# A change to a kernel

A Trainium2 kernel in raw Bass. Each change is traced through the code before it is run; then its result is given, and at the end why.

## The inputs

From the reference program:

~~~python
kernel_name = 'mk_sandwich_d1_jaxref_r4_68d77b'
~~~

The reference program's inputs, by name, type and shape:

~~~text
L0_attn_x: float32 [2, 4096, 256]
L0_attn_W_in: float32 [256, 1024]
L0_attn_conv_w: float32 [512, 1, 4]
L0_attn_conv_b: float32 [512]
L0_attn_W_xproj: float32 [512, 48]
L0_attn_W_dt: float32 [16, 512]
L0_attn_b_dt: float32 [512]
L0_attn_A_log: float32 [512, 16]
L0_attn_D_skip: float32 [512]
L0_attn_W_out: float32 [512, 256]
L0_ffn_router: float32 [256, 8]
L0_ffn_experts_gate: float32 [8, 256, 128]
L0_ffn_experts_up: float32 [8, 256, 128]
L0_ffn_experts_down: float32 [8, 128, 256]
L0_ffn_shared_gate: float32 [256, 256]
L0_ffn_shared_up: float32 [256, 256]
L0_ffn_shared_down: float32 [256, 256]
~~~

## The kernel

This version passes the check below. Parts that the changes do not touch are left out, as marked.

~~~python
from contextlib import ExitStack
import concourse.bass as bass
from concourse import mybir
class Stage:
    def __init__(self, sem, per):
        self.sem, self.per = sem, per
    def at(self, chunk, k=None):
        value = chunk * self.per + (self.per if k is None else k)
        return max(value, 0)
def mamba_moe_kernel(nc, x, w_in, conv_w, conv_b, w_xproj, w_dt, b_dt, a_log, d_skip, w_out,
                     router, e_gate, e_up, e_down, s_gate, s_up, s_down, out):
    f32 = mybir.dt.float32
    ALU, ACT, X = mybir.AluOpType, mybir.ActivationFunctionType, mybir.AxisListType.X
    P = 128
    BATCH, LENGTH, DM = x.shape
    DI, TAPS = conv_w.shape[0], conv_w.shape[2]
    NS = a_log.shape[1]
    RANK = w_dt.shape[0]
    E = router.shape[1]
    T = 512
    NT = T // P
    KM = DM // P
    J = DI // P
    SH = s_gate.shape[1] // P
    F = SH + E
    CHUNKS = BATCH * LENGTH // T
    EPS = 1e-5
    ROW_B, ROW_DT, ROW_C, ROW_K = 0, 32, 64, 96
    XD_ROWS = ROW_C + NS
    HTS = 2
    DAS = 2
    HS = 3
    with ExitStack() as ctx:
# ... lines 34 to 37 left out
        def stage(name, per):
            return Stage(ctx.enter_context(nc.semaphore(name)), per)
        WIN = sb("w_in_sb", [P, KM, 2 * DI])
        WG = sb("w_gate_sb", [P, KM, F, P])
        WU = sb("w_up_sb", [P, KM, F, P])
        WD = sb("w_down_sb", [P, F, DM])
        WO = sb("w_out_sb", [P, J, DM])
        WX = sb("w_xproj_sb", [P, J, XD_ROWS])
# ... lines 46 to 51 left out
        ANEG = sb("a_neg", [P, J, NS])
# ... lines 53 to 55 left out
        IDN = sb("ident", [P, P])
        RANKS = sb("ranks", [P, E])
        XA = sb("xa", [P, NT, DM])
        XT = sb("x_t", [P, KM, T])
        HALO = sb("halo", [P, BATCH, J, TAPS - 1])
        HEAD = sb("head", [P, J, TAPS - 1])
        HEAD1, HEAD2 = sb("head1", [P, J, 2]), sb("head2", [P, J, 1])
        U = sb("u", [P, 2, J, T])
        YD = sb("y_d", [P, J, T])
        SZ = sb("silu_z", [P, 2, J, T])
# ... lines 66 to 73 left out
        YT = sb("y_t", [P, NT, DI])
        XR = sb("xr", [P, 2, NT, DM])
        X1T = sb("x1_t", [P, KM, T])
        TG = sb("silu_gate", [P, 2, T])
        UP_HF = sb("up_hidden", [P, 4, T])
        UP, HF = UP_HF[:, 0:2, :], UP_HF[:, 2:4, :]
        YB = UP_HF
        CB = sb("coef_rows", [P, 2, T])
        XN, YN = (t[:, :, :].rearrange("p j t -> p (j t)").rearrange("p (a d) -> p a d", a=NT) for t in (UP, TG))
# ... lines 83 to 89 left out
        RM = sb("r_mask", [P, NT, E])
        COEF = sb("coef", [P, NT, E])
        B_ROWS = nc.dram_tensor("b_rows_hbm", [2, NS, T], f32).ap()
        K_ROWS = nc.dram_tensor("coef_rows_hbm", [2, E, T], f32).ap()
        HT = [ps(f"ht{i}") for i in range(HTS)]
        DN = [ps("dn0"), ps("dn1")]
        RP, RQ, RL = (DN[0][:, 64 + 32 * i:64 + 32 * i + NT * E].rearrange("p (a e) -> p a e", a=NT)
# ... lines 97 to 99 left out
        const_ld, xa_ld = stage("const_ld", 0), stage("xa_ld", 16)
        xr_ld, out_st = stage("xr_ld", 16), stage("out_st", 16)
        bb_ld = [stage(f"bb{i}_ld", 16 * NS // 2) for i in range(2)]
        cb_ld = [stage(f"cb{i}_ld", 16 * E // 2) for i in range(2)]
        b_out, k_out = stage("b_out", 16), stage("k_out", 16)
        zeroed, ident_made, consts = stage("zeroed", 0), stage("ident_made", 0), stage("consts", 0)
        a_exp, ffn_ld = stage("a_exp", 0), stage("ffn_ld", 0)
        ht_full = stage("ht_full", NT * NS)
        full = {w: stage(f"{w}_full", n) for w, n in dict(
            yd=J, xt=KM, xin=J, z=J, x1t=KM, gt=F, up=F, cf=1, xd=1, ct=1, dl=J).items()}
        o_full, rt_full = stage("o_full", NT), stage("rt_full", 1)
        down = stage("down", F)
        ex = stage("ex", NS * J)
        yd, y_first, y_last, xt = stage("yd", J), stage("y_first", NT), stage("y_last", NT), stage("xt", KM)
        rstd = {w: stage(f"rstd_{w}_s", 2) for w in ("xa", "o", "x1", "y")}
        softplus = stage("softplus", J)
        halo = stage("halo_s", J)
        x1t, tg, up = stage("x1t_s", KM), stage("tg_s", F), stage("up_s", F)
        rex, cff = stage("rex", 1), stage("cff", 1)
# ... lines 119 to 125 stand in the diff
        resid = {"o": stage("resid_o", NT)}
        y_gate = stage("y_gate", J)
        conv, conv_last = stage("conv", (J - 1) * TAPS), stage("conv_last", TAPS)
        u_s, sz = stage("u_s", J), stage("sz", J)
        z_raw = stage("z_raw", 2)
        RT_STEPS = 18
        rt = stage("rt", RT_STEPS)
        bu = stage("bu", 2 * NS)
        hf = stage("hf", SH + 2 * E)
        du = stage("du", J)
        head = stage("head_s", 6)
# ... lines 137 to 140 left out
        SLOTS = NS * NT
        XIN_PE, TAP0_ACT, CONV = (3, 4, 7, 8), (4, 5, 8, 8), (6, 7, 10, 10)
        POOL_J, POOL_CONV = J - 1, 13
        YD_PE, YD_DVE, Y_GATE, OUT_PE = (1, 4), (3, 3, 5, 5), 4, (5, 5, 6, 6)
        Y_POOL = 8
        O_STATS, X1_STATS, X1T_PE = 8, 9, 10
        PAIR_AT = (12, 22, 32, 42, 50)
        ROUTER_PE, ROUTE_DVE, ROUTE_EXP = 14, (16, 18, 19), 16
        XD_PE, CF_PE, CT_PE = 18, 20, 48
        DL_PE, DL_ACT = (28, 29, 38, 39), (30, 30, 40, 40)
        XA_STATS, XA_MEAN, XA_RSTD, XA_NORM, XT_PE, XT_ACT = (16, 16, 26, 36), 42, 47, 50, 61, 62
        DU_POOL = (58, 58, 60, 60)
# ... lines 153 to 159 stand in the diff
        def yd_bank(j):
            return RING[j] if j < 2 else DN[j - 2]
        def z_bank(j):
            return DN[j] if j < 2 else ring_bank("z", j)
        def added(c, q):
# ... lines 165 to 183 left out
        RING_USE = [("yd", -1, j, j) for j in range(2)] + [("xin", 1, j, j % 2) for j in range(J)]
# ... lines 185 to 188 left out
        ring_free = {"yd": (yd, 1), "xt": (xt, 1), "xin": (conv, TAPS), "z": (sz, 1),
# ... lines 190 to 193 left out
        def ring_bank(what, k):
            return RING[RING_USE[ring_place(what, k)][3]]
        def ring_user_before(s, lo, what, k):
            at = ring_place(what, k)
            back, bank = 0, RING_USE[at][3]
            while lo - back >= -2:
                at -= 1
# ... lines 201 to 207 stand in the diff
                    return freed.sem, freed.at(s - back + part, per * (kb + 1))
            return xt.sem, 0
        def run(body):
            for s in range(-2, CHUNKS + 2):
                body(s, s, s % 2)
        def parts(lo):
            return exists(lo), exists(lo - 1), exists(lo + 1)
        def exists(chunk):
            return 0 <= chunk < CHUNKS
        def tokens(dram, batch, index):
            return dram[batch, bass.ds(index * T, T), :].rearrange("(a p) d -> p a d", p=P)
        block = ctx.enter_context(nc.Block())
        @block.sync
        def _(sp):
            loads = [
                (WIN[:, :, :], w_in.rearrange("(k p) c -> p k c", p=P)),
# ... lines 224 to 227 left out
                (ANEG[:, :, :], a_log.rearrange("(j p) n -> p j n", p=P)),
# ... lines 229 to 241 left out
            sp.dma_start(XA[:, :, :], tokens(x, 0, 0)).then_inc(xa_ld.sem, 16)
            with nc.allow_non_contiguous_dma(reason="512 values each"):
                for dst, src in loads:
                    sp.dma_start(dst, src).then_inc(const_ld.sem, 16)
            sp.wait_ge(zeroed.sem, 1)
            wx = w_xproj.rearrange("(j p) c -> p j c", p=P)
            for row, col in ((ROW_B, RANK), (ROW_DT, 0), (ROW_C, RANK + NS)):
                width = RANK if row == ROW_DT else NS
                sp.dma_start(WX[:, :, row:row + width], wx[:, :, col:col + width])\
                  .then_inc(const_ld.sem, 16)
            with nc.allow_non_contiguous_dma(reason="a router row has 8 values"):
                for dst, src in ffn_loads:
                    sp.dma_start(dst, src).then_inc(ffn_ld.sem, 16)
            def b_store(c, r):
                sp.wait_ge(xd.sem, xd.at(c))
                sp.dma_start(B_ROWS[r, :, :], XD[ROW_B:ROW_B + NS, r, :]).then_inc(b_out.sem, 16)
            def b_row(c, r, n):
                if n < 2:
                    if n == 0:
                        sp.wait_ge(b_out.sem, b_out.at(c))
                    sp.wait_ge(bu.sem, bu.at(c - 1, 2 * (n + NS - 2) + 2))
                else:
                    sp.wait_ge(bu.sem, bu.at(c, 2 * (n - 2) + 2))
                sp.dma_start(BB[:, n % 2, :], over_partitions(B_ROWS[r, n:n + 1, :]))\
                  .then_inc(bb_ld[n % 2].sem, 16)
            def coef_row(c, rc, e):
                if e == 0:
                    sp.wait_ge(cff.sem, cff.at(c))
                    sp.dma_start(K_ROWS[rc, :, :], XD[ROW_K:ROW_K + E, rc, :]).then_inc(k_out.sem, 16)
                    sp.wait_ge(k_out.sem, k_out.at(c))
                if e >= 2:
                    sp.wait_ge(hf.sem, hf.at(c, hf_done(SH + e - 2)))
                sp.dma_start(CB[:, e % 2, :], over_partitions(K_ROWS[rc, e:e + 1, :]))\
# ... lines 275 to 277 left out
            def body(s, lo, r, half):
                with_scan, ffn, prep = parts(lo)
                for t in range(SLOTS):
                    n = t // NT
                    if t % NT == 0:
                        if with_scan and n + 2 < NS:
                            b_row(s, r, n + 2)
                        if prep and n + 2 >= NS:
                            b_row(s + 1, 1 - r, n + 2 - NS)
                    if lo + 2 > 0 and exists(lo + 2) and t == 2:
# ... lines 288 to 294 stand in the diff
                    if ffn and t == 4:
                        again, stored = tokens(x, 1 - r, half + r - 1), out_st.at(s - 3)
                        sp.wait_ge(out_st.sem, stored)
                        sp.dma_start(XR[:, (s - 1) % 2, :, :], again)\
# ... lines 299 to 301 left out
                    for e in range(2, E):
                        if ffn and t == hf_slot(SH + e - 2) + 1:
                            coef_row(s - 1, 1 - r, e)
                    if prep and t == XD_PE + 2:
# ... lines 306 to 321 stand in the diff
                    for q in ADDS.get(t + 1, ()):
                        if with_scan:
                            transpose_state(s, q)
                    for q in LAST_Q.get(t, ()):
# ... lines 326 to 329 left out
                    if prep:
                        prep_part(s, lo, 1 - r, t)
                    if exists(lo + 2) and t == XT_PE:
                        x_t(s, lo)
            def x_t(s, lo):
                pe.wait_ge(norm["xa"].sem, norm["xa"].at(s + 2))
                for k in range(KM):
                    pe.wait_ge(*ring_user_before(s, lo, "xt", k))
                    for a in range(NT):
                        last = nc.tensor.transpose(ring_bank("xt", k)[:, a * P:(a + 1) * P],
                                                   XA[:, a, k * P:(k + 1) * P], IDN[:, :])
                    last.then_inc(full["xt"].sem, 1)
            def x_in(s, lo, j):
# ... lines 343 to 345 left out
                for k in range(KM):
                    last = nc.tensor.matmul(ring_bank("xin", j)[:, :], WIN[:, k, j * P:(j + 1) * P],
                                            XT[:, k, :], start=(k == 0), stop=(k == KM - 1))
                last.then_inc(full["xin"].sem, 1)
            def transpose_state(c, q):
# ... lines 351 to 353 left out
                before, p = (c, q - HTS) if q >= HTS else (c - 1, q - HTS + SLOTS)
                pe.wait_ge(*added(before, p))
                for j in range(J):
                    last = nc.tensor.transpose(HT[q % HTS][:, j * P:(j + 1) * P],
                                               H[:, (NS * c + n) % HS, j, a * P:(a + 1) * P], IDN[:, :])
                last.then_inc(ht_full.sem, 1)
            def transpose_y(s, lo, j):
# ... lines 361 to 363 left out
                else:
                    pe.wait_ge(norm["y"].sem, norm["y"].at(s - 2))
                for a in range(NT):
                    nc.tensor.matmul(yd_bank(j)[:, a * P:(a + 1) * P], YT[:, a, j * P:(j + 1) * P], IDN[:, :],
                                     start=(a == 0), stop=False, is_transpose=True, skip_group_check=True)
            def transpose_last(s, a, js):
                pe.wait_ge(*added(s - 1, SLOTS - NT + a))
                for j in js:
                    step = nc.tensor.matmul(yd_bank(j)[:, a * P:(a + 1) * P], YB[:, a, j * P:(j + 1) * P], IDN[:, :],
# ... lines 373 to 376 left out
            def project_out(c, j):
                pe.wait_ge(y_gate.sem, y_gate.at(c, j + 1))
                if j == 0:
                    pe.wait_ge(yd.sem, yd.at(c))
                    pe.wait_ge(norm["y"].sem, norm["y"].at(c - 1))
                for a in range(NT):
                    last = nc.tensor.matmul(DN[a // 2][:, (a % 2) * DM:(a % 2 + 1) * DM],
# ... lines 384 to 386 left out
                    if j == J - 1:
                        last.then_inc(o_full.sem, 1)
            def ffn_part(s, lo, t):
                c = s - 1
                for half in range(2):
                    if t == YD_PE[half]:
                        for j in (2 * half, 2 * half + 1):
                            transpose_y(s, lo, j)
                        for a in range(NT):
                            transpose_last(s, a, (2 * half, 2 * half + 1))
# ... lines 397 to 399 left out
                if t == X1T_PE:
                    if exists(lo + 1):
                        pe.wait_ge(z_raw.sem, z_raw.at(s + 1))
                    for a in range(NT):
                        pe.wait_ge(norm["x1"].sem, norm["x1"].at(c, a + 1))
                        for k in range(KM):
                            last = nc.tensor.transpose(DN[k][:, a * P:(a + 1) * P],
                                                       XN[:, a, k * P:(k + 1) * P], IDN[:, :])
                            if a == NT - 1:
                                last.then_inc(full["x1t"].sem, 1)
                if t == ROUTER_PE:
                    pe.wait_ge(x1t.sem, x1t.at(c))
                    for a in range(NT):
                        for k in range(KM):
                            last = nc.tensor.matmul(DN[0][:, a * E:(a + 1) * E],
                                                    X1T[:, k, a * P:(a + 1) * P], WR[:, k, :],
                                                    start=(k == 0), stop=(k == KM - 1))
                    last.then_inc(rt_full.sem, 1)
                for f in range(F):
                    if t == gate_slot(f):
# ... lines 420 to 422 left out
                        bank = ring_bank("gt", f)
                        for k in range(KM):
                            last = nc.tensor.matmul(bank[:, :], WG[:, k, f, :], X1T[:, k, :],
                                                    start=(k == 0), stop=(k == KM - 1))
                        last.then_inc(full["gt"].sem, 1)
                    if t == up_slot(f):
                        pe.wait_ge(*ring_user_before(s, lo, "up", f))
                        bank = ring_bank("up", f)
                        for k in range(KM):
                            last = nc.tensor.matmul(bank[:, :], WU[:, k, f, :], X1T[:, k, :],
                                                    start=(k == 0), stop=(k == KM - 1))
                        last.then_inc(full["up"].sem, 1)
                    if t == down_slot(f):
                        down_part(c, f)
                if t == CF_PE:
                    pe.wait_ge(rt.sem, rt.at(c))
                    pe.wait_ge(*ring_user_before(s, lo, "cf", 0))
                    bank = ring_bank("cf", 0)
                    for a in range(NT):
                        last = nc.tensor.matmul(bank[0:E, a * P:(a + 1) * P], COEF[:, a, :],
                                                IDN[:, :], start=True, stop=True)
                    last.then_inc(full["cf"].sem, 1)
            def down_part(c, f):
# ... lines 446 to 448 left out
                for a in range(NT):
                    last = nc.tensor.matmul(DN[a // 2][:, (a % 2) * DM:(a % 2 + 1) * DM],
# ... lines 451 to 453 left out
                last.then_inc(down.sem, 1)
            def prep_part(s, lo, o, t):
                c = s + 1
                for j in range(J):
# ... lines 458 to 470 stand in the diff
                    pe.wait_ge(*ring_user_before(s, lo, "xd", 0))
                    for j in range(J):
                        pe.wait_ge(u_s.sem, u_s.at(c, j + 1))
                        last = nc.tensor.matmul(ring_bank("xd", 0)[0:XD_ROWS, :], WX[:, j, :], U[:, o, j, :],
                                                start=(j == 0), stop=(j == J - 1))
                    last.then_inc(full["xd"].sem, 1)
                for j in range(J):
                    if t == DL_PE[j]:
# ... lines 479 to 481 left out
                        nc.tensor.matmul(ring_bank("dl", j)[:, :],
# ... lines 483 to 485 left out
                if t == CT_PE:
                    pe.wait_ge(xd.sem, xd.at(c))
                    pe.wait_ge(*ring_user_before(s, lo, "ct", 0))
                    for a in range(NT):
                        last = nc.tensor.matmul(ring_bank("ct", 0)[:, a * NS:(a + 1) * NS],
                                                XD[ROW_C:ROW_C + NS, o, a * P:(a + 1) * P],
                                                IDN[ROW_C:ROW_C + NS, ROW_C:ROW_C + NS],
                                                start=True, stop=True)
                    last.then_inc(full["ct"].sem, 1)
# ... lines 495 to 503 stand in the diff
                    act.wait_ge(scan.sem, scan.at(s - 1, NS * J - DAS + i + 1))
                else:
                    act.wait_ge(scan.sem, scan.at(s, i - DAS + 1))
                if n == 0:
                    act.wait_ge(softplus.sem, softplus.at(s, j + 1))
                nc.scalar.activation(DA[i % DAS][:, :], DL[:, r, j, :], ACT.Exp,
                                     scale=ANEG[:, j, n:n + 1]).then_inc(ex.sem, 1)
            def first_state(s, r, a):
# ... lines 512 to 514 left out
                nc.scalar.activation(YT[:, a, :], HT[a % HTS][:, :], ACT.Copy, scale=CT[:, r, a, 0:1])\
                  .then_inc(y_first.sem, 1)
            def last_state(c, r, q):
# ... lines 518 to 520 left out
                nc.scalar.activation(YB[:, a, :], HT[q % HTS][:, :], ACT.Copy, scale=CT[:, r, a, NS - 1:NS])\
                  .then_inc(y_last.sem, 1)
            def normed(w, c, dst, src):
# ... lines 524 to 526 left out
                for a in range(NT):
                    nc.scalar.activation(dst[:, a, :], src[:, a, :], ACT.Identity,
                                         bias=MR[w][:, a:a + 1], scale=RS[w][:, a:a + 1])\
                      .then_inc(norm[w].sem, 1)
            def normed_y(c):
                act.wait_ge(shift["y"].sem, shift["y"].at(c))
                act.wait_ge(hf.sem, hf.at(c))
                for a in range(NT):
                    nc.scalar.activation(YN[:, a, :], DN[a // 2][:, (a % 2) * DM:(a % 2 + 1) * DM], ACT.Identity,
                                         bias=MR["y"][:, a:a + 1], scale=RS["y"][:, a:a + 1])\
                      .then_inc(norm["y"].sem, 1)
            def body(s, lo, r):
                with_scan, ffn, prep = parts(lo)
# ... lines 540 to 545 stand in the diff
                    if ffn and t == 1:
                        last_state(s - 1, o, SLOTS - NT + 2)
                    if with_scan and ahead < SLOTS:
                        decay(s, r, ahead)
                    if prep and ahead >= SLOTS:
                        decay(s + 1, o, ahead - SLOTS)
                    if prep and t == U_EARLY:
                        for k in range(2):
                            silu_u(s + 1, o, k)
                    if with_scan and NT < t <= 2 * NT:
# ... lines 556 to 568 stand in the diff
                            act.wait_ge(full["xt"].sem, full["xt"].at(s + 2, k + 1))
                            act.wait_ge(full["z"].sem, full["z"].at(s + 1))
                            nc.scalar.activation(XT[:, k, :], ring_bank("xt", k)[:, :], ACT.Copy)\
                              .then_inc(xt.sem, 1)
            def ffn_part(s, lo, o, t):
                c = s - 1
                if t == X1_STATS:
                    normed("x1", c, XN, XR[:, c % 2, :, :])
                if t == X1T_PE:
                    for k in range(KM):
                        act.wait_ge(full["x1t"].sem, full["x1t"].at(c, k + 1))
                        act.wait_ge(full["up"].sem, full["up"].at(c - 1))
                        nc.scalar.activation(X1T[:, k, :], DN[k][:, :], ACT.Copy)\
                          .then_inc(x1t.sem, 1)
                if t == ROUTE_EXP:
                    act.wait_ge(rt.sem, rt.at(c, 2))
                    nc.scalar.activation(RP[:, :, :], RP[:, :, :], ACT.Exp).then_inc(rex.sem, 1)
                for f in range(F):
                    if t == silu_slot(f):
                        act.wait_ge(full["gt"].sem, full["gt"].at(c, f + 1))
                        if f == 0:
                            act.wait_ge(stream.sem, stream.at(c - 1))
                        act.wait_ge(hf.sem, hf.at(c, up_used(f - 2)) if f >= 2 else hf.at(c - 1, up_used(F + f - 2)))
                        nc.scalar.activation(TG[:, f % 2, :], ring_bank("gt", f)[:, :], ACT.Silu)\
                          .then_inc(tg.sem, 1)
                    if t == up_slot(f) + 1:
                        act.wait_ge(full["up"].sem, full["up"].at(c, f + 1))
                        nc.scalar.activation(UP[:, f % 2, :], ring_bank("up", f)[:, :], ACT.Copy)\
                          .then_inc(up.sem, 1)
                if t == CF_PE + 1:
                    act.wait_ge(full["cf"].sem, full["cf"].at(c))
                    nc.scalar.activation(XD[ROW_K:ROW_K + E, o, :], ring_bank("cf", 0)[0:E, :],
                                         ACT.Copy).then_inc(cff.sem, 1)
            def silu_u(c, o, k):
                if k == POOL_J:
                    act.wait_ge(conv_last.sem, conv_last.at(c))
                else:
                    act.wait_ge(conv.sem, conv.at(c, TAPS * (k + 1)))
                nc.scalar.activation(U[:, o, k, :], U[:, o, k, :], ACT.Silu).then_inc(u_s.sem, 1)
            def prep_part(s, lo, o, t):
                c = s + 1
                for j in range(J):
                    if t == TAP0_ACT[j]:
                        act.wait_ge(full["xin"].sem, full["xin"].at(c, j + 1))
                        act.wait_ge(head.sem, head.at(c))
                        nc.scalar.activation(HALO[:, o, j, :], ring_bank("xin", j)[:, T - TAPS + 1:], ACT.Copy)\
# ... lines 615 to 617 left out
                        nc.scalar.activation(U[:, o, j, TAPS - 1:], ring_bank("xin", j)[:, TAPS - 1:], ACT.Identity,
                                             bias=CB_[:, j:j + 1], scale=CW[:, j, TAPS - 1:])\
                          .then_inc(tap0.sem, 1)
                        if j == POOL_J:
                            act.wait_ge(o_full.sem, o_full.at(c - 2))
                            act.wait_ge(conv_last.sem, conv_last.at(c - 1))
                            nc.scalar.activation(U[:, o, j, 0:TAPS - 1], ring_bank("xin", j)[:, 0:TAPS - 1], ACT.Copy,
                                                 scale=CW[:, j, TAPS - 1:]).then_inc(scaled.sem, 1)
                            for k in range(TAPS - 1):
                                back = TAPS - 1 - k
                                nc.scalar.activation(YD[:, k, back:], ring_bank("xin", j)[:, 0:T - back], ACT.Copy,
                                                     scale=CW[:, j, k:k + 1]).then_inc(scaled.sem, 1)
                for j in range(2):
                    if t == Z_ACT[j]:
                        act.wait_ge(full["z"].sem, full["z"].at(c, j + 1))
                        act.wait_ge(y_gate.sem, y_gate.at(s - 1))
                        nc.scalar.activation(SZ[:, o, j, :], DN[j][:, :], ACT.Copy).then_inc(z_raw.sem, 1)
                for what, k in (SILU if exists(lo) else SILU_FIRST).get(t, ()):
                    if what == "u":
                        silu_u(c, o, k)
                    else:
                        if k < 2:
# ... lines 640 to 646 stand in the diff
                    act.wait_ge(b_out.sem, b_out.at(c - 2))
                    nc.scalar.activation(XD[0:XD_ROWS, o, :], ring_bank("xd", 0)[0:XD_ROWS, :], ACT.Copy)\
                      .then_inc(xd.sem, 1)
                for j in range(J):
                    if t == DL_ACT[j]:
                        act.wait_ge(full["dl"].sem, full["dl"].at(c, j + 1))
                        act.wait_ge(du.sem, du.at(c - 2))
                        nc.scalar.activation(DL[:, o, j, :], ring_bank("dl", j)[:, :], ACT.Softplus,
                                             bias=BDT[:, j:j + 1]).then_inc(softplus.sem, 1)
                if t == CT_PE + 1:
                    act.wait_ge(full["ct"].sem, full["ct"].at(c))
                    act.wait_ge(add_c.sem, add_c.at(c - 2))
                    nc.scalar.activation(CT[:, o, :, :].rearrange("p a n -> p (a n)"),
                                         ring_bank("ct", 0)[:, 0:NT * NS], ACT.Copy).then_inc(ct.sem, 1)
            run(body)
        @block.vector
        def _(dve):
            nc.vector.memset(WX[:, :, :], 0.0)
            nc.vector.memset(HALO[:, :, :, :], 0.0)
            nc.vector.memset(CARRY[:, :, :, :], 0.0)
            nc.vector.memset(ONE[:, :], 1.0)
# ... lines 668 to 678 stand in the diff
                    dve.wait_ge(bu.sem, bu.at(s, 2 * n + j // 2 + 1))
                if j == 0:
                    dve.wait_ge(ht_full.sem, ht_full.at(s, NT * (n - HS + 1)))
                    dve.wait_ge(carry.sem, carry.at(s, n - HS + 1))
                nc.vector.tensor_tensor_scan(H[:, (NS * s + n) % HS, j, :], DA[(n * J + j) % DAS][:, :],
                                             BU[:, (2 * n + j // 2) % 4, j % 2, :],
                                             CARRY[:, r, n, j:j + 1], ALU.mult, ALU.add)\
                  .then_inc(scan.sem, 1)
            def add_state(c, r, q):
# ... lines 688 to 690 left out
                nc.vector.scalar_tensor_tensor(YT[:, a, :], HT[q % HTS][:, :], CT[:, r, a, n:n + 1],
                                               YT[:, a, :], ALU.mult, ALU.add).then_inc(add_c.sem, 1)
            def skip_u(c, o, j, prepared):
                dve.wait_ge(conv_last.sem, conv_last.at(prepared))
                dve.wait_ge(full["yd"].sem, full["yd"].at(c, j + 1))
                dve.wait_ge(o_full.sem, o_full.at(c - 1))
                nc.vector.scalar_tensor_tensor(YD[:, j, :], U[:, o, j, :], DSK[:, j:j + 1], yd_bank(j)[:, :],
                                               ALU.mult, ALU.add).then_inc(yd.sem, 1)
# ... lines 699 to 705 left out
            def add_stream_o(c, a):
                dve.wait_ge(xr_ld.sem, xr_ld.at(c))
                dve.wait_ge(rstd["o"].sem, rstd["o"].at(c))
                nc.vector.scalar_tensor_tensor(XR[:, c % 2, a, :], dn(a), RS["o"][:, a:a + 1], XR[:, c % 2, a, :],
                                               ALU.mult, ALU.add).then_inc(resid["o"].sem, 1)
            def dn(a):
                return DN[a // 2][:, (a % 2) * DM:(a % 2 + 1) * DM]
# ... lines 713 to 725 stand in the diff
                    if with_scan and t == SLOTS - 1:
                        for q in ADDS[SLOTS]:
                            add_state(s, r, q)
                    for a in range(NT):
                        if exists(lo + 2) and t == XA_STATS[a]:
                            dve.wait_ge(xa_ld.sem, xa_ld.at(s + 2))
                            moments("xa", s + 2, a, XA[:, a, :])
                    if exists(lo + 2) and t == XA_MEAN:
# ... lines 734 to 741 left out
            def route(c, i):
                if i == 2:
                    dve.wait_ge(rex.sem, rex.at(c))
                elif i > 0:
                    dve.wait_ge(rt.sem, rt.at(c, i))
                logits = DN[0][:, 0:NT * E].rearrange("p (a e) -> p a e", a=NT)
                if i == 0:
                    dve.wait_ge(rt_full.sem, rt_full.at(c))
                    last = nc.vector.tensor_reduce(RMAX, logits, X, ALU.max)
                elif i == 1:
                    last = nc.vector.tensor_tensor(RP[:, :, :], logits, over(RMAX), ALU.subtract)
                elif i == 2:
                    last = nc.vector.tensor_reduce(RSUM, RP[:, :, :], X, ALU.add)
                elif i == 3:
                    last = nc.vector.reciprocal(RINV, RSUM)
                elif i == 4:
                    last = nc.vector.tensor_tensor(RP[:, :, :], RP[:, :, :], over(RINV), ALU.mult)
                elif i in (5, 11):
                    src = RP if i == 5 else RL
                    last = nc.vector.tensor_reduce(R1, src[:, :, :], X, ALU.max)
                elif i in (6, 12):
                    src = RP if i == 6 else RL
                    last = nc.vector.tensor_tensor(RQ[:, :, :], src[:, :, :], over(R1), ALU.is_equal)
                elif i in (7, 13):
                    last = nc.vector.tensor_tensor(RQ[:, :, :], RQ[:, :, :], RANKS[:, :].unsqueeze(1).to_broadcast([P, NT, E]), ALU.mult)
                elif i in (8, 14):
                    last = nc.vector.tensor_reduce(R1, RQ[:, :, :], X, ALU.max)
                elif i in (9, 15):
                    dst = RM if i == 9 else RQ
                    last = nc.vector.tensor_tensor(dst[:, :, :], RQ[:, :, :], over(R1), ALU.is_equal)
                elif i == 10:
                    last = nc.vector.scalar_tensor_tensor(RL[:, :, :], RM[:, :, :], -4.0, RP[:, :, :],
                                                          ALU.mult, ALU.add)
                elif i == 16:
                    last = nc.vector.tensor_tensor(RM[:, :, :], RM[:, :, :], RQ[:, :, :], ALU.add)
                else:
                    last = nc.vector.tensor_tensor(COEF[:, :, :], RM[:, :, :], RP[:, :, :], ALU.mult)
                last.then_inc(rt.sem, 1)
            def ffn_part(c, o, t, prepared):
# ... lines 781 to 788 left out
                if t == X1_STATS:
                    for a in range(NT):
                        add_stream_o(c, a)
                    for a in range(NT):
                        dve.wait_ge(resid["o"].sem, resid["o"].at(c, a + 1))
                        moments("x1", c, a, XR[:, c % 2, a, :])
                    moments_end("x1", c)
                if t == ROUTE_DVE[0]:
                    route(c, 0)
                    route(c, 1)
                for half in range(2):
# ... lines 800 to 805 stand in the diff
                        if t != CONV[j]:
                            continue
                        bank = ring_bank("xin", j)
                        if i == 0:
                            dve.wait_ge(tap0.sem, tap0.at(c, j + 1))
                            dve.wait_ge(head.sem, head.at(c))
                            nc.vector.scalar_tensor_tensor(U[:, o, j, 0:TAPS - 1], bank[:, 0:TAPS - 1],
                                                           CW[:, j, TAPS - 1:], HEAD[:, j, :],
                                                           ALU.mult, ALU.add).then_inc(conv.sem, 1)
                        k = TAPS - 2 - i
                        back = TAPS - 1 - k
                        dve.wait_ge(conv.sem, conv.at(c, TAPS * j + i + 1))
                        nc.vector.scalar_tensor_tensor(U[:, o, j, back:], bank[:, 0:T - back], CW[:, j, k:k + 1],
                                                       U[:, o, j, back:], ALU.mult, ALU.add)\
# ... lines 820 to 822 left out
        def _(pool):
            nc.gpsimd.memset(IDN[:, :], 0.0).then_inc(ident_made.sem, 1)
            pool.wait_ge(ident_made.sem, 1)
            nc.gpsimd.affine_select(out=IDN[:, :], in_=IDN[:, :], compare_op=ALU.not_equal, fill=1.0,
                                    base=0, pattern=[[-1, P]], channel_multiplier=1)\
              .then_inc(ident_made.sem, 1)
# ... lines 829 to 835 stand in the diff
                pool.wait_ge(halo.sem, halo.at(c - 2))
                pool.wait_ge(conv.sem, conv.at(c - 1))
                pool.wait_ge(conv_last.sem, conv_last.at(c - 1))
                nc.gpsimd.tensor_tensor(HEAD[:, :, :], HALO[:, o, :, :], taps(0, 3), ALU.mult).then_inc(head.sem, 1)
                nc.gpsimd.tensor_tensor(HEAD1[:, :, :], HALO[:, o, :, 1:], taps(1, 2), ALU.mult)\
                  .then_inc(head.sem, 1)
                nc.gpsimd.tensor_tensor(HEAD2[:, :, :], HALO[:, o, :, 2:], taps(2, 1), ALU.mult)\
                  .then_inc(head.sem, 1)
                pool.wait_ge(head.sem, head.at(c, 3))
                nc.gpsimd.tensor_tensor(HEAD[:, :, 0:2], HEAD[:, :, 0:2], HEAD1[:, :, :], ALU.add)\
                  .then_inc(head.sem, 1)
                pool.wait_ge(head.sem, head.at(c, 4))
                nc.gpsimd.tensor_tensor(HEAD[:, :, 0:1], HEAD[:, :, 0:1], HEAD2[:, :, :], ALU.add)\
                  .then_inc(head.sem, 1)
                pool.wait_ge(head.sem, head.at(c, 5))
                nc.gpsimd.tensor_tensor(HEAD[:, :, :], HEAD[:, :, :],
                                        CB_[:, :].unsqueeze(2).to_broadcast([P, J, TAPS - 1]), ALU.add)\
                  .then_inc(head.sem, 1)
            def add_taps(c, o, j):
                pool.wait_ge(scaled.sem, scaled.at(c))
                pool.wait_ge(tap0.sem, tap0.at(c))
                nc.gpsimd.tensor_tensor(U[:, o, j, 0:TAPS - 1], U[:, o, j, 0:TAPS - 1], HEAD[:, j, :], ALU.add)\
                  .then_inc(conv_last.sem, 1)
                for i in range(TAPS - 1):
                    k = TAPS - 2 - i
                    back = TAPS - 1 - k
                    pool.wait_ge(conv_last.sem, conv_last.at(c, i + 1))
                    nc.gpsimd.tensor_tensor(U[:, o, j, back:], U[:, o, j, back:], YD[:, k, back:], ALU.add)\
                      .then_inc(conv_last.sem, 1)
            def rstd_of(w, c):
                used = resid[w] if w == "o" else norm[w]
                pool.wait_ge(stats[w].sem, stats[w].at(c))
                pool.wait_ge(used.sem, used.at(c - 1))
                nc.gpsimd.tensor_tensor(VE[w][:, :], MV[w][:, :, 1], EPS4[:, :], ALU.add)\
# ... lines 870 to 876 left out
                nc.gpsimd.tensor_tensor(MR[w][:, :], MV[w][:, :, 0], RS[w][:, :], ALU.mult)\
# ... lines 878 to 883 left out
                else:
                    nc.gpsimd.tensor_tensor(MR[w][:, :], MR[w][:, :], MINUS4[:, :], ALU.mult)\
                      .then_inc(shift[w].sem, 1)
            def add_stream_y(c):
                pool.wait_ge(norm["y"].sem, norm["y"].at(c))
                nc.gpsimd.tensor_tensor(XR[:, c % 2, :, :], XR[:, c % 2, :, :], YN, ALU.add).then_inc(stream.sem, 1)
            def inflow(s, n, h):
# ... lines 891 to 897 left out
                nc.gpsimd.tensor_tensor(BU[:, (2 * n + h) % 4, :, :], DU[:, 2 * h:2 * h + 2, :],
                                        BB[:, n % 2, :].unsqueeze(1).to_broadcast([P, 2, T]),
                                        ALU.mult).then_inc(bu.sem, 1)
            def body(s, lo, r):
                with_scan, ffn, prep = parts(lo)
                o = 1 - r
                for t in range(SLOTS):
                    n = t // NT
                    if exists(lo - 2) and t == 0:
# ... lines 907 to 913 left out
                        inflow(s, n + 1, t % NT // 2)
                    if t == 0 and ffn:
                        keep_state(s - 1, o, NS - 1)
                    if ffn and t == O_STATS:
# ... lines 918 to 933 stand in the diff
            def keep_state(c, r, n):
                pool.wait_ge(scan.sem, scan.at(c, (n + 1) * J))
                nc.gpsimd.tensor_tensor(CARRY[:, r, n, :], H[:, (NS * c + n) % HS, :, T - 1],
                                        ONE[:, 0:1].to_broadcast([P, J]), ALU.mult).then_inc(carry.sem, 1)
            def gate_y(c, o, j):
                pool.wait_ge(yd.sem, yd.at(c, j + 1))
                pool.wait_ge(sz.sem, sz.at(c))
                nc.gpsimd.tensor_tensor(YD[:, j, :], YD[:, j, :], SZ[:, o, j, :], ALU.mult).then_inc(y_gate.sem, 1)
            def hidden(c, f):
# ... lines 943 to 945 left out
                nc.gpsimd.tensor_tensor(HF[:, f % 2, :], TG[:, f % 2, :], UP[:, f % 2, :], ALU.mult).then_inc(hf.sem, 1)
                if f >= SH:
# ... lines 948 to 950 left out
                    nc.gpsimd.tensor_tensor(HF[:, f % 2, :], HF[:, f % 2, :], CB[:, e % 2, :], ALU.mult)\
                      .then_inc(hf.sem, 1)
            def prep_part(c, s, o, t):
                for j in range(J):
                    if t == DU_POOL[j]:
# ... lines 956 to 958 left out
                        nc.gpsimd.tensor_tensor(DU[:, j, :], DL[:, o, j, :], U[:, o, j, :], ALU.mult)\
# ... lines 960 to 984 left out
~~~

## The check

Each version is built for the chip and then run in the instruction-level simulator with its race detector on. The run must end, and the outputs must be finite and agree with the reference within bounds. A version can fail by a data race, a semaphore race, a deadlock, NaN or inf, wrong values, a read of memory that it has not written, or a refusal by the build. The simulator fills memory that was never written with NaN and refuses most reads of bytes that still belong to an earlier tile.

## Change 1, to the kernel above

~~~diff
--- before.py
+++ after.py
@@ -119,7 +119,7 @@
         xd, ct = stage("xd_s", 1), stage("ct_s", 1)
         tap0, scaled = stage("tap0", J), stage("scaled", TAPS)
         shift = {w: stage(f"shift_{w}", n) for w, n in dict(xa=2, o=2, x1=2, y=2).items()}
-        stream = stage("stream", 1)
+        stream, tail = stage("stream", 1), stage("tail", NT)
         scan, add_c, carry = stage("scan", NS * J), stage("add_c", (NS - 2) * NT), stage("carry_s", NS)
         stats = {w: stage(f"stats_{w}_s", 2 * NT) for w in ("xa", "o", "x1", "y")}
         norm = {w: stage(f"norm_{w}", NT) for w in ("xa", "x1", "y")}
@@ -153,7 +153,8 @@
         Z_PE, Z_ACT, Y_STATS = (9, 9, 58, 60), (8, 8), 61
         U_EARLY, HEAD_POOL = 7, 15
         SILU = {14: [("u", 2), ("u", 3)], 60: [("z", j) for j in range(J)]}
-        SILU_FIRST = {14: SILU[14] + SILU[60][:2], 60: SILU[60][2:]}
+        SILU_FIRST = {14: SILU[14] + SILU[60]}
+        WARM = 32
         ADDS = {t: (t - NT - 2, t - NT - 1) for t in range(NT + 2, SLOTS, 2)}
         ADDS[SLOTS] = (SLOTS - NT - 2, SLOTS - NT - 1)
         LAST_Q = {0: (SLOTS - NT, SLOTS - NT + 1), 1: (SLOTS - NT + 2, SLOTS - NT + 3)}
@@ -201,7 +202,8 @@
                 if at < 0:
                     at, back = len(RING_USE) - 1, back + 1
                 before, part, kb, bank_before = RING_USE[at]
-                if bank_before == bank and 0 <= lo - back + part < CHUNKS:
+                first = 1 if before == "z" else 0
+                if bank_before == bank and first <= lo - back + part < CHUNKS:
                     if before == "xin" and kb == POOL_J:
                         return scaled.sem, scaled.at(s - back + part)
                     freed, per = ring_free[before]
@@ -288,7 +290,11 @@
                         following, transposed = tokens(x, r, half + 1), full["xt"].at(s + 1)
                         sp.wait_ge(full["xt"].sem, transposed)
                         sp.dma_start(XA[:, :, :], following).then_inc(xa_ld.sem, 16)
-                    if exists(lo - 2) and t == Y_POOL + 2:
+                    if lo == CHUNKS + 1 and t == 0:
+                        for a in range(NT):
+                            sp.wait_ge(tail.sem, a + 1)
+                            sp.dma_start(tokens(out, r, half - 1)[:, a, :], XR[:, s % 2, a, :]).then_inc(out_st.sem, 16)
+                    if exists(lo - 2) and lo != CHUNKS + 1 and t == Y_POOL + 2:
                         result, added = tokens(out, r, half - 1), stream.at(s - 2)
                         sp.wait_ge(stream.sem, added)
                         sp.dma_start(result, XR[:, s % 2, :, :]).then_inc(out_st.sem, 16)
@@ -306,16 +312,18 @@
                         b_store(s + 1, 1 - r)
             for s in range(-2, CHUNKS + 2):
                 body(s, s, s % 2, s // 2)
-            sp.wait_ge(out_st.sem, out_st.at(CHUNKS - 1))
+            sp.wait_ge(out_st.sem, out_st.at(CHUNKS - 2) + NT * 16)
         IDENT_MADE = 2 + E
         CONST_LOADS, FFN_LOADS = (7 + 3) * 16, (2 + 4 * KM + 2) * 16
         @block.tensor
         def _(pe):
-            pe.wait_ge(consts.sem, 1)
-            pe.wait_ge(const_ld.sem, CONST_LOADS)
             pe.wait_ge(ident_made.sem, IDENT_MADE)
+            for i in range(WARM):
+                nc.tensor.matmul(HT[i % HTS][:, 0:P], IDN[:, :], IDN[:, :], start=True, stop=True)
             def body(s, lo, r):
                 with_scan, ffn, prep = parts(lo)
+                if lo == -1:
+                    pe.wait_ge(const_ld.sem, CONST_LOADS)
                 if lo == 1:
                     pe.wait_ge(ffn_ld.sem, FFN_LOADS)
                 for t in range(SLOTS):
@@ -458,13 +466,17 @@
                     if t == XIN_PE[j]:
                         x_in(s, lo, j)
                 for j in range(J):
-                    if t == Z_PE[j]:
-                        if j < 2:
+                    if t == (Z_PE[j] if lo >= 0 else Z_PE[0]):
+                        if lo < 0 and j >= 2:
+                            pe.wait_ge(z_raw.sem, z_raw.at(c, j - 1))
+                        elif j < 2:
+                            pe.wait_ge(sz.sem, sz.at(s, j + 3))
                             pe.wait_ge(resid["o"].sem, resid["o"].at(s - 1, 2 * j + 2))
                         else:
                             pe.wait_ge(*ring_user_before(s, lo, "z", j))
+                        bank = z_bank(j) if lo >= 0 else DN[j % 2]
                         for k in range(KM):
-                            last = nc.tensor.matmul(z_bank(j)[:, :], WIN[:, k, DI + j * P:DI + (j + 1) * P],
+                            last = nc.tensor.matmul(bank[:, :], WIN[:, k, DI + j * P:DI + (j + 1) * P],
                                                     XT[:, k, :], start=(k == 0), stop=(k == KM - 1))
                         last.then_inc(full["z"].sem, 1)
                 if t == XD_PE:
@@ -495,9 +507,7 @@
             run(body)
         @block.scalar
         def _(act):
-            act.wait_ge(const_ld.sem, CONST_LOADS)
-            nc.scalar.activation(ANEG[:, :, :], ANEG[:, :, :], ACT.Exp).then_inc(a_exp.sem, 1)
-            act.wait_ge(consts.sem, 1)
+            act.wait_ge(zeroed.sem, 1)
             def decay(s, r, i):
                 n, j = i // J, i % J
                 if i < DAS:
@@ -540,6 +550,12 @@
                 o = 1 - r
                 for t in range(SLOTS):
                     ahead = t + DAS
+                    if lo == -1 and t == 0:
+                        act.wait_ge(const_ld.sem, CONST_LOADS)
+                        nc.scalar.activation(ANEG[:, :, :], ANEG[:, :, :], ACT.Exp).then_inc(a_exp.sem, 1)
+                        act.wait_ge(consts.sem, 1)
+                    if lo == CHUNKS and t == 0:
+                        normed_y(s - 2)
                     if ffn and t == 0:
                         last_state(s - 1, o, SLOTS - NT)
                         last_state(s - 1, o, SLOTS - NT + 1)
@@ -556,13 +572,13 @@
                         first_state(s, r, t - NT - 1)
                     if ffn and t == 1:
                         last_state(s - 1, o, SLOTS - 1)
-                    if exists(lo - 2) and t == 2:
+                    if exists(lo - 2) and lo != CHUNKS and t == 2:
                         normed_y(s - 2)
                     if ffn:
                         ffn_part(s, lo, o, t)
                     if prep:
                         prep_part(s, lo, o, t)
-                    if exists(lo + 2) and t == XA_NORM:
+                    if exists(lo + 2) and t == (XA_NORM if lo != -1 else DL_ACT[0] - 1):
                         normed("xa", s + 2, XA, XA)
                     if exists(lo + 2) and t == XT_ACT:
                         for k in range(KM):
@@ -640,7 +656,7 @@
                             act.wait_ge(z_raw.sem, z_raw.at(c, k + 1))
                         else:
                             act.wait_ge(full["z"].sem, full["z"].at(c, k + 1))
-                        raw = SZ[:, o, k, :] if k < 2 else ring_bank("z", k)[:, :]
+                        raw = SZ[:, o, k, :] if k < 2 else (z_bank(k) if lo >= 0 else DN[k % 2])[:, :]
                         nc.scalar.activation(SZ[:, o, k, :], raw, ACT.Silu).then_inc(sz.sem, 1)
                 if t == XD_PE + 1:
                     act.wait_ge(full["xd"].sem, full["xd"].at(c))
@@ -668,11 +684,13 @@
             nc.vector.memset(HALF4[:, :], -0.5)
             nc.vector.memset(MINUS4[:, :], -1.0)
             nc.vector.memset(EPS4[:, :], EPS).then_inc(zeroed.sem, 1)
-            dve.wait_ge(const_ld.sem, CONST_LOADS)
-            dve.wait_ge(ident_made.sem, IDENT_MADE)
-            dve.wait_ge(a_exp.sem, 1)
-            nc.vector.tensor_scalar(ANEG[:, :, :], ANEG[:, :, :], -1.0, None, ALU.mult).then_inc(consts.sem, 1)
-            dve.wait_ge(consts.sem, 1)
+            dve.wait_ge(zeroed.sem, 1)
+            def finish_constants():
+                dve.wait_ge(const_ld.sem, CONST_LOADS)
+                dve.wait_ge(ident_made.sem, IDENT_MADE)
+                dve.wait_ge(a_exp.sem, 1)
+                nc.vector.tensor_scalar(ANEG[:, :, :], ANEG[:, :, :], -1.0, None, ALU.mult).then_inc(consts.sem, 1)
+                dve.wait_ge(consts.sem, 1)
             def scan_step(s, r, n, j):
                 dve.wait_ge(ex.sem, ex.at(s, n * J + j + 1))
                 if j % 2 == 0:
@@ -713,13 +731,22 @@
             def body(s, lo, r):
                 with_scan, ffn, prep = parts(lo)
                 o = 1 - r
+                if lo == -1:
+                    finish_constants()
                 for t in range(SLOTS):
+                    if lo == CHUNKS + 1 and t == 0:
+                        for a in range(NT):
+                            dve.wait_ge(norm["y"].sem, norm["y"].at(s - 2, a + 1))
+                            nc.vector.tensor_tensor(XR[:, s % 2, a, :], XR[:, s % 2, a, :], YN[:, a, :], ALU.add)\
+                              .then_inc(tail.sem, 1)
                     if with_scan:
                         scan_step(s, r, t // J, t % J)
                     if ffn:
                         ffn_part(s - 1, o, t, s if with_scan else s - 1)
                     if prep:
                         conv_part(s + 1, o, t)
+                    if lo == -1 and t == POOL_CONV:
+                        add_first_taps(s + 1, o, POOL_J)
                     for q in ADDS.get(t, ()):
                         if with_scan and q >= NT:
                             add_state(s, r, q)
@@ -800,6 +827,18 @@
                     if t == ROUTE_DVE[1 + half]:
                         for i in range(8):
                             route(c, 8 * half + 2 + i)
+            def add_first_taps(c, o, j):
+                dve.wait_ge(scaled.sem, scaled.at(c))
+                dve.wait_ge(tap0.sem, tap0.at(c))
+                dve.wait_ge(head.sem, head.at(c))
+                nc.vector.tensor_tensor(U[:, o, j, 0:TAPS - 1], U[:, o, j, 0:TAPS - 1], HEAD[:, j, :], ALU.add)\
+                  .then_inc(conv_last.sem, 1)
+                for i in range(TAPS - 1):
+                    k = TAPS - 2 - i
+                    back = TAPS - 1 - k
+                    dve.wait_ge(conv_last.sem, conv_last.at(c, i + 1))
+                    nc.vector.tensor_tensor(U[:, o, j, back:], U[:, o, j, back:], YD[:, k, back:], ALU.add)\
+                      .then_inc(conv_last.sem, 1)
             def conv_part(c, o, t):
                 for j in range(POOL_J):
                     for i in range(TAPS - 1):
@@ -829,7 +868,6 @@
             for e in range(E):
                 nc.gpsimd.memset(RANKS[:, e:e + 1], float(E - e)).then_inc(ident_made.sem, 1)
             pool.wait_ge(zeroed.sem, 1)
-            pool.wait_ge(consts.sem, 1)
             def before_chunk(c, o):
                 def taps(k, width):
                     return CW[:, :, k:k + 1].to_broadcast([P, J, width])
@@ -918,16 +956,19 @@
                         rstd_of("o", s - 1)
                     if ffn and t == X1_STATS:
                         rstd_of("x1", s - 1)
-                    if exists(lo - 2) and t == Y_POOL:
+                    if exists(lo - 2) and lo != CHUNKS + 1 and t == Y_POOL:
                         add_stream_y(s - 2)
                     if exists(lo + 2) and t == XA_RSTD:
                         rstd_of("xa", s + 2)
                     for f in range(F):
                         if ffn and t == hf_slot(f):
                             hidden(s - 1, f)
-                    if prep and t == POOL_CONV:
+                    if prep and lo >= 0 and t == POOL_CONV:
                         add_taps(s + 1, o, POOL_J)
-                    if exists(lo + 2) and t == HEAD_POOL:
+                    if exists(lo + 2) and lo > -2 and t == HEAD_POOL:
+                        before_chunk(s + 2, r)
+                    if lo == -2 and t == XA_RSTD + 1:
+                        pool.wait_ge(const_ld.sem, CONST_LOADS)
                         before_chunk(s + 2, r)
                     if prep:
                         prep_part(s + 1, s, o, t)
~~~

### Trace

1. Hunks in order.
- `tail` semaphore is new.
- `SILU_FIRST` puts all four z silus at t=14; `WARM = 32`.
- `ring_user_before` skips "z" of chunk 0.
- SP stores the last chunk as four DMAs gated by `tail`; the closing `out_st` value changes.
- PE drops the `consts` wait, moves `const_ld` to lo=-1 and adds 32 matmuls into `HT`.
- PE z of chunk 0 runs at t=9 into `DN[j % 2]`, with waits on `z_raw` and `sz`.
- ACT waits `zeroed` first; the `ANEG` Exp moves to lo=-1. `normed_y` comes earlier at lo=CHUNKS, and `normed("xa")` goes to t=29 at lo=-1. The z silu source changes.
- DVE gets `finish_constants` at lo=-1, the tail adds on `XR`, and `add_first_taps` for chunk 0.
- Pool drops the `consts` wait, the last `add_stream_y` and the chunk 0 `add_taps`; `before_chunk(0)` moves to t=48 behind `const_ld`.

2. Constants. Who reads loaded data in body -2? PE does only `x_t` at t=61 (`XA`, `IDN`), and `IDN` is behind `ident_made` 10 = 1+1+8. ACT does `normed("xa")` and the `XT` copy. DVE does moments of `XA` behind `xa_ld`. Pool's `before_chunk(0)` reads `CW` and `CB_`, now behind `pool.wait_ge(const_ld.sem, CONST_LOADS)`, and `HALO`, behind `zeroed`. The value 160 is all ten DMAs, so no partial count is trusted. PE reads `WIN` and `WX` only from lo=-1, behind 160; the `WX` memset reaches it through `zeroed`, the SP wait and the later DMAs.

3. `ANEG`. ACT at lo=-1, t=0 waits `const_ld`, does Exp (`a_exp` 1), then waits `consts` 1. DVE enters body -1, waits `a_exp`, negates, increments `consts`. A cycle would need ACT's body -2 to depend on DVE's body -1. ACT's last work there is the `XT` copy at t=62, fed by PE t=61, ACT t=50, pool t=47 and DVE t=42, all in body -2. The first `decay` comes at t=62 of body -1, after `consts`.

4. Warm matmuls. Output is `HT[i % HTS][:, 0:P]`, 128 fp32 columns = 512 bytes, inside one bank; both operands are SBUF. Nobody reads `HT` before `ht_full`, and the first real transposes are on the same TensorE, whose matmuls start and complete in program order by the Trainium skill's tensor engine page. Each has `start=True`, and transposes later rewrite all the columns read.

5. z of chunk 0, s=-1, c=0, t=9. j=0: `sz.at(-1,3)` = max(-1,0)=0, writes DN[0]. j=1: 0, DN[1]. j=2: `z_raw.at(0,1)` = 1, meaning ACT copied DN[0]. j=3: `z_raw.at(0,2)` = 2, DN[1] copied. ACT at t=8 waits `full["z"]` 1 and 2, which PE issues before the j=2 wait. PE gets there through xin 2 and 3, needing `conv` from DVE t=6,7 and `tap0` from ACT t=4,5; ACT's t=7 `silu_u` 0,1 also needs only those. Taps j=2,3 precede `Z_ACT` in ACT's t=8. The chain is acyclic.

6. At ACT t=14, silus of z0,z1 read `SZ` after `z_raw`; z2,z3 read DN[0],DN[1] after `full["z"]` 3 and 4. Who overwrites DN next? Chunk 1's z at lo=0: j=0 waits `sz.at(0,3)`=3 (z2 silued), j=1 waits 4 (z3). The printed `yd`, `project_out`, x1t and down uses begin with ffn, s=1, later in the PE queue. That closes both the bank conflict and the lost data. For a middle trip s=3, `sz.at(3,3)`=15 is supplied at ACT t=60 of body 2.

7. Ring. With z absent for chunk 0, does the next user still wait on a real predecessor? For "z", part is 1 if its wait is to match chunk s+1, though that entry is in left-out lines; `first = 1` rejects just chunk value 0, and the loop continues backwards to the former holder of that bank. Thus x_t at lo=-1 waits on an existing release, not on a z read that never occurs there. `ring_bank("z", k)` is untouched for lo>=0, and the conditional avoids it at lo=-1. `XT` is refilled only after `full["z"].at(0)`=4, all matmuls.

8. `add_first_taps(0)`, DVE t=13 at lo=-1. Waits: `scaled`=4 (one plus three), `tap0`=4, `head`=6. It writes `U[...,0:3]`, then three adds with waits `conv_last` 1,2,3, ending at 4. Reads of `YD[:, k, back:]` match ACT's writes `YD[:, k, back:]`. The operands start on partition 0 in SBUF. `silu_u(3)` waits 4 at ACT t=14.

9. Can `conv_last` be met by mixed increments? Pool's first increment is chunk 1's `add_taps` in body 0; pool's `before_chunk(1)` at t=15 of body -1 already waits `conv_last.at(0)`=4. So 1..4 are DVE's and 5..8 pool's, ordered. The same wait protects `HEAD` from being rewritten while DVE reads it.

10. `normed("xa")` at lo=-1, t=29, for chunk 1. It needs pool t=47 and DVE t=42 of body -1. Do those need ACT after t=29? DVE's conv, taps and moments need ACT t<=8 and `xa_ld`; the SP load needs `full["xt"].at(0)`, done in body -2. Pool up to t=47 has `before_chunk(1)` only; `DU_POOL` starts at 58, after the softplus need. PE's t=28 dl does not hold DVE or pool. ACT stalls but proceeds.

11. `normed_y` at lo=CHUNKS, t=0, for chunk CHUNKS-2. It waits `shift["y"]` and `hf`. The y statistics slot is 61 of body CHUNKS-1; the exact y lines are left out, and nothing printed there needs ACT's body CHUNKS. `YN` aliases `TG`, protected by `hf.at(c)`; `last_state` writes `YB` over `UP_HF`, a different buffer. Chunk CHUNKS-2 is normalised once, because t=2 is excluded for that body.

12. Last chunk, body CHUNKS+1. ACT's `normed_y(CHUNKS-1)` at t=2 gives four `norm["y"]` increments. DVE waits for a+1 of them, adds `XR[:, s % 2, a, :]` and `YN[:, a, :]`, increments `tail`. SP waits a+1 and stores 256 columns to the matching a. Parity: CHUNKS is even, so r=1, half-1=CHUNKS/2-1, right batch and block. The residual writes of `XR` are DVE's own and were waited through `resid["o"]`; ACT's `XR` read precedes the x1 transposes that lead to `hf`.

13. Counts. `stream` now ends at CHUNKS-1; the greatest printed wait is `stream.at(CHUNKS-2)` = CHUNKS-1. `out_st` total: (CHUNKS-1)*16+64, equal to `out_st.at(CHUNKS-2) + NT * 16`. Intermediate `XR` load waits reach at most `out_st.at(CHUNKS-3)`, issued before any tail store.

14. Weighing. No step left an unordered access or an unmet wait. The riskiest new access is PE's lo=0 z write over DN banks still holding chunk 0's z2,z3; `pe.wait_ge(sz.sem, sz.at(s, j + 3))` closes it. Residual risk is in unprinted y-statistics and ring lines. The forecast is a pass.

Verdict before the run: it passes the check (chance of passing: 86 in 100).

### Result

The version passed the check. It also gave the right result on a Trainium2 chip.

## Why change 1 passed

A near version failed with a data race:

~~~text
PsumBankConflict: PSUM bank conflict (core 0): Activation READ(ring1) and the earlier PE WRITE(ring1) both use PSUM bank 7, partitions 0-31, and nothing orders them: the earlier instruction is PE instruction #76 and engine Activation is only synchronized with PE instructions through #64.
Prior Instruction I-1117 :  PE Matmult out=[dt.float32@ring1_set+384:[[512, 128], [1, 128]]] in=[dt.float32@ident_set:[[128, 128], [1, 128]], dt.float32@xa_set+896:[[1024, 128], [1, 128]]] start_tensor_calc=True stop_tensor_calc=True is_transpose=True tile_size=(128, 128) tile_position=(0, 0)  update:S[xt_full]++1
[cut]
~~~

From that version to this one:

~~~diff
--- before.py
+++ after.py
@@ -203,5 +203,6 @@
                     at, back = len(RING_USE) - 1, back + 1
                 before, part, kb, bank_before = RING_USE[at]
-                if bank_before == bank and 0 <= lo - back + part < CHUNKS:
+                first = 1 if before == "z" else 0
+                if bank_before == bank and first <= lo - back + part < CHUNKS:
                     if before == "xin" and kb == POOL_J:
                         return scaled.sem, scaled.at(s - back + part)
~~~

The place most easily broken is the ring wait of `x_t` in body -1. Chunk 0's z2 and z3 now go to `DN[j % 2]`, and `normed("xa")` moved from t=50 to t=29, ahead of the softplus reads at t=30 and 40. So `norm["xa"]` no longer holds the transposes of chunk 1 behind those reads.

In the near version `ring_user_before` could still return the `sz` release of chunk 0, given by ACT at t=14 for a z that never used the ring. PE could then write `ring1` early. With `first = 1 if before == "z" else 0` that entry is skipped, and the search goes back to the bank's real former user.

The message fits by count: 32 warm matmuls, 8 transposes, 8 for x_in, 8 for z, 4 for xd and 4 for dl make 64; 4 for ct and 8 transposes make 76. The Activation read, ordered only through #64, is likely the last `ACT.Softplus` read of a dl bank. The message as shown prints in full only the PE write, giving the other side just as `Activation READ(ring1)`, and the middle of `RING_USE` is not printed.

The deciding rule, from the message and the Trainium skill's PSUM page, is that two engines' accesses to one bank and quadrant must be ordered. In the old schedule z really used the ring and `normed("xa")` at t=50 followed the softplus reads.

The trace in hindsight. The forecast was right. Step 7 decided it: it saw that chunk 0's z must be skipped so that `x_t` waits on a real predecessor. It did not name the dl read, and step 10 tested the earlier `normed("xa")` only for deadlock, not for the order it had given PE. Step 14 called the DN reuse the riskiest access; the near run failed in the ring.

One false statement: step 10, "pool up to t=47 has `before_chunk(1)` only"; `rstd_of("xa", s + 2)` is also there, at `XA_RSTD` = 47.

Steps 7 and 11 rested partly on left-out ring and y-statistics lines; the pass settles those doubts for the simulator, and the chip's right result agrees.

To carry over. When a prologue moves a result out of a shared PSUM ring, check that the helper which picks the former bank user skips that result. When a normalisation is also issued earlier, list which bank reads it used to keep ahead of the next write.
